# A change to a kernel

A Trainium2 kernel in raw Bass. Each change is traced through the code before it is run; then its result is given, and at the end why.

## The inputs

From the reference program:

~~~python
kernel_name = 'mk_hybrid_d1_jaxref_r8_8b4b0c'
~~~

The reference program's inputs, by name, type and shape:

~~~text
L0_attn_a_query: float32 [4, 512, 256]
L0_attn_a_key: float32 [2, 256, 256]
L0_attn_a_value: float32 [2, 256, 256]
L0_attn_a_Wqkv: float32 [768, 256]
L0_attn_a_Wproj: float32 [256, 256]
L0_attn_a_bproj: float32 [256]
L0_attn_b_Wq: float32 [256, 2048]
L0_attn_b_Wk: float32 [256, 2048]
L0_attn_b_Wv: float32 [256, 2048]
L0_attn_b_Wb: float32 [256, 16]
L0_attn_b_bb: float32 [16]
L0_attn_b_Wg: float32 [256, 2048]
L0_attn_b_Wo: float32 [2048, 256]
L0_attn_b_qconv_w: float32 [2048, 4]
L0_attn_b_qconv_b: float32 [2048]
L0_attn_b_kconv_w: float32 [2048, 4]
L0_attn_b_kconv_b: float32 [2048]
L0_attn_b_qn_w: float32 [128]
L0_attn_b_qn_b: float32 [128]
L0_attn_b_kn_w: float32 [128]
L0_attn_b_kn_b: float32 [128]
L0_ffn_w1: float32 [256, 256]
L0_ffn_w3: float32 [256, 256]
L0_ffn_w2: float32 [256, 256]
L0_ffn_wr: float32 [8, 256]
~~~

## The kernel

This version passes the check below. Parts that the changes do not touch are left out, as marked.

~~~python
from contextlib import ExitStack
import concourse.bass as bass
from concourse import mybir
F32 = mybir.dt.float32
F32R = mybir.dt.float32r
ALU = mybir.AluOpType
ACT = mybir.ActivationFunctionType
AX = mybir.AxisListType
P = 128
EPS = 1e-5
NB, SEQ, D = 4, 512, 256
KD = D // P
NT = NB * SEQ // P
TPB = SEQ // P
NH, HN = 16, 16
SLOT = 32
HPG = P // HN
STACK = 3 * HN
HALF_ROWS = 64
SOFT_SCALE = float(HN) ** -0.5
NE = 8
LH, DK, TAPS = 16, 128, 4
LATER = TPB - 1
KEEP = SEQ + LATER * P
def f32(ap):
    return ap.bitcast(F32)
def split_passes(hi_a, lo_a, hi_b, lo_b):
    return ((hi_a, hi_b), (hi_a, lo_b), (lo_a, hi_b))
class Steps:
    pass
def layer_norm(nc, ctx, semaphore, tag, x_tok, ident, xn_hi, xn_lo, xt, tiles, group, depth=2, shared=None):
    cols, turns = group * P, len(xt) if xt else 1
    def sb(name, shape):
        return ctx.enter_context(nc.sbuf_tensor(f"ln_{name}_{tag}", shape, F32))
# ... lines 35 to 37 left out
    stats_done, aggregated, half_set, eps_added, rstd_ready, normed, transposed, hi_done, lo_done = (
        semaphore(f"ln_{s}_{tag}") for s in ("stats_done", "aggregated", "half_set", "eps_added", "rstd_ready",
                                             "normed", "transposed", "hi_done", "lo_done"))
# ... lines 41 to 44 left out
    def statistics(dve, g):
        for n in range(g * group, (g + 1) * group):
            dve.bn_stats(stats[:, n, :], x_tok[:, n, :]).then_inc(stats_done, 1)
        for n in range(g * group, (g + 1) * group):
            dve.wait_ge(stats_done, n + 1)
            dve.bn_aggr(mean_var[:, n, :], stats[:, n, :]).then_inc(aggregated, 1)
    def constants(pool):
        pool.memset(minus_half[:], -0.5).then_inc(half_set, 1)
        pool.wait_ge(half_set, 1)
    def deviations(pool, g):
        c = slice(g * group, (g + 1) * group)
        pool.wait_ge(aggregated, (g + 1) * group)
        pool.tensor_scalar(var_eps[:, c], mean_var[:, c, 1], EPS, None, ALU.add).then_inc(eps_added, 1)
        pool.wait_ge(eps_added, g + 1)
        pool.tensor_tensor(rstd[:, c], var_eps[:, c], minus_half[:], ALU.pow).then_inc(rstd_ready, 1)
    def normalise(dve, g):
        dve.wait_ge(rstd_ready, g + 1)
        if g >= depth:
            dve.wait_ge(transposed, KD * (g - depth + 1))
        for t in range(group):
            n = g * group + t
            dve.tensor_scalar(xn[:, g % depth, t, :], x_tok[:, n, :], mean_var[:, n, 0:1], rstd[:, n:n + 1],
                              ALU.subtract, ALU.mult).then_inc(normed, 1)
    def turn(pe, g, k, bank):
        for t in range(group):
            last = pe.transpose(bank[:, t * P:(t + 1) * P], xn[:, g % depth, t, k * P:(k + 1) * P], ident[:])
        last.then_inc(transposed, 1)
# ... lines 72 to 78 left out
    def transpose(pe, g, banks=None):
        banks = banks or xt[g % turns]
        if g >= turns:
            pe.wait_ge(lo_done, KD * (g - turns + 1))
        for t in range(group):
            pe.wait_ge(normed, g * group + t + 1)
            for k in range(KD):
                last = pe.transpose(banks[k][:, t * P:(t + 1) * P], xn[:, g % depth, t, k * P:(k + 1) * P], ident[:])
                if t == group - 1:
                    last.then_inc(transposed, 1)
    def high_parts(act, g, banks=None):
        for k in range(KD):
            high(act, g, k, (banks or xt[g % turns])[k][:])
    def low_parts(dve, g, banks=None):
        for k in range(KD):
# ... lines 94 to 99 stand in the diff
    return steps
def softmax_attention(nc, semaphore, x, w_qkv, w_stack, loads, bias_rows, x_tok, xn_hi, xn_lo, ident, ctx_tok, norm_tiles):
    groups = NB * KD
    tiles_per_group = HPG * TPB
    quads = HPG // 4
    chunks = quads * TPB
# ... lines 106 to 109 left out
    TURNS = 3
    with ExitStack() as ctx:
        def sb(name, shape, dt=F32):
            return ctx.enter_context(nc.sbuf_tensor(name, shape, dt))
        def psum(name, shape):
            return ctx.enter_context(nc.psum_tensor(name, shape, F32))
        def sem(name):
            return semaphore(name)
        w_raw = ctx_tok[:].rearrange("p b t d -> p (b t d)")[:, 0:KD * 3 * D].rearrange("p (k n) -> p k n", k=KD)
        w_hi = sb("a_w_hi", [P, KD, 3 * D], F32R)
        w_lo = sb("a_w_lo", [P, KD, 3 * D], F32R)
# ... lines 121 to 139 left out
        scores = [psum(f"a_scores{i}", [P, SEQ]) for i in range(TURNS)]
# ... lines 141 to 166 left out
        xt = [[scores_t[1 + k][:] for k in range(KD)]]
        ln = layer_norm(nc, ctx, semaphore, "a", x_tok, ident, xn_hi, xn_lo, xt, NT, TPB, 2, norm_tiles)
        x_loaded = [sem(f"x_loaded{b}") for b in range(NB)]
        w_qkv_loaded, w_loaded, ident_zero, ident_ready, set_up, w_hi_ready, w_lo_ready = (sem(n) for n in (
            "w_qkv_loaded", "w_loaded", "ident_zero", "ident_ready", "set_up", "w_hi_ready", "w_lo_ready"))
# ... lines 172 to 193 left out
        block = ctx.enter_context(nc.Block())
# ... lines 195 to 570 left out
            def normalise(q):
                dve.wait_ge(ctx_t_done, q + 1)
                view = misc[:].rearrange("p (t h e) -> p h t e", t=TPB, h=4)
                dve.reciprocal(rden[:, q % 2, :, :], view[:, :, :, HN]).then_inc(rden_done, 1)
                dve.wait_ge(rden_done, q + 1)
                dve.tensor_tensor(ctx_tok[:, :, :, q * HN:(q + 1) * HN], view[:, :, :, 0:HN],
                                  rden[:, q % 2, :, :].unsqueeze(3).to_broadcast([P, 4, TPB, HN]),
                                  ALU.mult).then_inc(ctx_done, 1)
# ... lines 579 to 631 left out
def project_context(nc, semaphore, w, ctx_tok, ident, x_tok, ln, w_in):
    with ExitStack() as ctx:
        ctx_hi, ctx_lo = (ctx.enter_context(nc.sbuf_tensor(f"p_ctx_{n}", [P, 2, KD, SEQ], F32R)) for n in ("hi", "lo"))
        w_hi, w_lo = (ctx.enter_context(nc.sbuf_tensor(f"p_w_{n}", [P, KD, D], F32R)) for n in ("hi", "lo"))
        turned = [[ctx.enter_context(nc.psum_tensor(f"p_turned{i}{k}", [P, SEQ], F32)) for k in range(KD)]
                  for i in range(2)]
# ... lines 638 to 640 left out
        w_hi_ready, w_lo_ready, turned_done, hi_done, lo_done, acc_done, added = (
            semaphore(s) for s in ("p_w_hi_ready", "p_w_lo_ready", "p_turned_done", "p_hi_done", "p_lo_done",
                                   "p_acc_done", "p_added"))
        block = ctx.enter_context(nc.Block())
        @block.tensor
        def _(pe):
            def turn(b):
                if b >= 2:
                    pe.wait_ge(lo_done, KD * (b - 1))
                for k in range(KD):
                    for t in range(TPB):
                        last = pe.transpose(turned[b % 2][k][:, t * P:(t + 1) * P],
                                            ctx_tok[:, b, t, k * P:(k + 1) * P], ident[:])
                last.then_inc(turned_done, 1)
# ... lines 655 to 677 left out
        def _(act):
            act.activation(w_hi[:], w[:], ACT.Copy).then_inc(w_hi_ready, 1)
            for b in range(NB):
                act.wait_ge(turned_done, b + 1)
                if b >= 2:
                    act.wait_ge(acc_done, 2 * (b - 1))
                for k in range(KD):
                    act.activation(ctx_hi[:, b % 2, k, :], turned[b % 2][k][:], ACT.Copy).then_inc(hi_done, 1)
                if b == 0:
                    act.activation(w_in_hi[:], w_in_raw[:], ACT.Copy).then_inc(w_in_hi_done, 1)
            ln.high_parts(act, 0, turned[0])
        @block.gpsimd
        def _(pool):
            ln.constants(pool)
            for g in range(2):
                ln.deviations(pool, g)
        @block.vector
        def _(dve):
            def low_parts(b):
                for k in range(KD):
                    dve.wait_ge(hi_done, KD * b + k + 1)
                    dve.tensor_tensor(ctx_lo[:, b % 2, k, :], turned[b % 2][k][:], f32(ctx_hi[:, b % 2, k, :]),
                                      ALU.subtract).then_inc(lo_done, 1)
# ... lines 701 to 703 left out
            for b in range(NB):
# ... lines 705 to 715 left out
                elif b == 1:
                    dve.wait_ge(w_in_hi_done, 1)
                    dve.tensor_tensor(w_in_lo[:], w_in_raw[:], f32(w_in_hi[:]), ALU.subtract).then_inc(w_in_lo_done, 1)
                    ln.normalise(dve, 0)
                elif b == 2:
# ... lines 721 to 727 stand in the diff
            return ctx.enter_context(nc.sbuf_tensor(f"f_{name}_{tag}", shape, dt))
        def psum(name, shape):
            return ctx.enter_context(nc.psum_tensor(f"f_{name}_{tag}", shape, F32))
# ... lines 731 to 737 stand in the diff
        masked = sb("masked", [P, NT, NE])
        same = sb("same", [P, NT, NE])
        ranked = sb("ranked", [P, NT, NE])
        top = sb("top", [P, 2, NT])
        first = sb("first", [P, 2, NT])
        chosen = sb("chosen", [P, 2, NT, NE])
        gap = sb("gap", [P, NT])
        ratio = sb("ratio", [P, NT])
# ... lines 746 to 753 stand in the diff
        up = [psum(f"up{i}", [P, SEQ]) for i in range(2)]
        mid = [psum(f"mid{i}", [P, 2, D]) for i in range(2)]
        sums = psum("sums", [P, SEQ])
        rows = sums[0:NE, :]
        turned = psum("turned", [P, (NT + KD) * NE])
        logits_ps = turned[:, 0:NT * NE].rearrange("p (t e) -> p t e", e=NE)
        tail = turned[:, NT * NE:].rearrange("p (k e) -> p k e", e=NE)
        counted, done = (2, 1) if ln else (0, 0)
        ln = ln or layer_norm(nc, ctx, semaphore, tag, x_tok, ident, xn_hi, xn_lo, None, NT, TPB, 2, norm_tiles)
        names = ("rank_set", "router_done", "router_read", "logits_done", "route",
                 "gap_ready", "ratio_ready", "gates_ready", "up_done", "up_read", "mid_done", "mid_read", "acc_done",
                 "summed_ready", "tail_done", "tail_read", "rows_done", "rows_added", "stored", "slots_set", "fold_ready")
# ... lines 766 to 771 stand in the diff
            if ahead:
                ahead.load(sp)
            if out is not None:
                tokens = out.rearrange("b (t p) d -> p (b t) d", p=P)
                sp.dma_start(tokens[:, 1:, :], x_tok[:, 1:, :]).then_inc(stored, 16)
                sp.dma_start(tokens[NE:, 0, :], x_tok[NE:, 0, :]).then_inc(stored, 16)
                sp.wait_ge(rows_added, 1)
                sp.dma_start(tokens[0:NE, 0, :], x_tok[0:NE, 0, :]).then_inc(stored, 16)
                sp.wait_ge(stored, 48)
        @block.gpsimd
        def _(pool):
            if counted == 0:
# ... lines 784 to 789 stand in the diff
            if ahead:
                ahead.split(pool)
        @block.tensor
        def _(pe):
            def router(g):
                tok, j = slice(g * SEQ, (g + 1) * SEQ), 0
                pe.wait_ge(ln.lo_done, KD * (g + 1))
# ... lines 797 to 834 left out
            for g in range(NB + 1):
                if g < NB:
# ... lines 837 to 843 left out
                    if g + 2 < NB:
                        ln.transpose(pe, g + 2, xt)
# ... lines 846 to 851 stand in the diff
                    pe.wait_ge(mid_read, t // 2 + 1)
                j = t % (P // SLOT)
# ... lines 854 to 857 left out
            pe.wait_ge(summed_ready, 1)
            for k in range(KD):
                last = pe.matmul(tail[:, k, :], summed[:, k * P:(k + 1) * P], fold[:], start=True, stop=True)
            last.then_inc(tail_done, 1)
            pe.wait_ge(tail_read, 1)
            for k in range(KD):
                last = pe.matmul(rows[:, 0:D], summed_t[:, k, :], w2[:, k, :], start=(k == 0), stop=(k == KD - 1))
            last.then_inc(rows_done, 1)
        @block.scalar
# ... lines 867 to 872 stand in the diff
                    act.wait_ge(logits_done, g - 1)
                act.activation(logit_rows[:, g % 2, :], rows, ACT.Copy).then_inc(router_read, 1)
# ... lines 875 to 894 left out
        def _(dve):
            for g in range(counted, 2):
                ln.statistics(dve, g)
            for g in range(done, NB):
                ln.normalise(dve, g)
                if g >= done + 1:
                    ln.low_parts(dve, g - 1, xt)
# ... lines 902 to 907 stand in the diff
            dve.wait_ge(rank_set, NE)
# ... lines 909 to 939 left out
            dve.tensor_tensor(weight[:, 1, :], ratio[:], weight[:, 0, :], ALU.mult).then_inc(route, 1)
            dve.wait_ge(route, step + 3)
            for pick in range(2):
                dve.tensor_tensor(gates[:, pick, :, :], chosen[:, pick, :, :],
                                  weight[:, pick, :].unsqueeze(2).to_broadcast(wide), ALU.mult).then_inc(route, 1)
# ... lines 945 to 1039 stand in the diff
    pool.tensor_tensor(w_lo[:, :, part, :], w_raw[:, :, part, :], f32(w_hi[:, :, part, :]),
                       ALU.subtract).then_inc(ready, 1)
def first_head_weights(semaphore, w_raw, w_hi, w_lo, wo_hi, wo_lo, wo_raw, w_heads, others):
    loaded, constants_loaded, hi_done, ready, wo_hi_done, wo_ready = (semaphore(n) for n in (
        "first_loaded", "first_constants_loaded", "first_hi_done", "first_ready", "wo_hi_done", "wo_ready"))
    def load(sp):
        sp.dma_start(w_raw[:], w_heads[0]).then_inc(loaded, 16)
# ... lines 1047 to 1049 left out
    def split(pool):
# ... lines 1051 to 1055 left out
        pool.tensor_scalar(wo_hi[:], wo_raw[:], 1.0, 0.0, ALU.mult, ALU.add).then_inc(wo_hi_done, 1)
        pool.wait_ge(wo_hi_done, 1)
        pool.tensor_tensor(wo_lo[:], wo_raw[:], f32(wo_hi[:]), ALU.subtract).then_inc(wo_ready, 1)
        pool.wait_ge(wo_ready, 1)
# ... lines 1060 to 1066 stand in the diff
    with ExitStack() as ctx:
        def sb(name, shape, dt=F32):
            return ctx.enter_context(nc.sbuf_tensor(f"l_{name}", shape, dt))
        def psum(name, shape=(P, SEQ)):
            return ctx.enter_context(nc.psum_tensor(f"l_{name}", list(shape), F32))
        def sem(name):
            return semaphore(f"l_{name}")
        Q, K, G, V = range(4)
# ... lines 1075 to 1080 stand in the diff
        conv = norm_tiles[-1][:].rearrange("p a t d -> p (a t d)").rearrange("p (a b s) -> p a b s", a=2, b=2)
        stats = sb("stats", [P, 2, 2 * TPB, 6])
        small = sb("small", [P, 8, 2 * TPB])
        scale = sb("scale", [P, 2, 2 * TPB])
        shift = sb("shift", [P, 2, 2 * TPB])
        normed = sb("normed", [P, 2, TPB, DK])
# ... lines 1087 to 1103 stand in the diff
        keep_loaded = [sem(f"keep_loaded{i}") for i in range(2)]
        q_proj, k_proj, g_proj, v_proj = (sem(n) for n in ("q_proj", "k_proj", "g_proj", "v_proj"))
# ... lines 1106 to 1108 left out
        turned, stats_done, norm_done, returned, qk_ready = (
            (sem(f"{n}_q"), sem(f"{n}_k")) for n in ("turned", "stats_done", "norm_done", "returned", "qk_ready"))
# ... lines 1111 to 1119 left out
        block = ctx.enter_context(nc.Block())
        def wait(eng, semaphore, count):
            if not isinstance(count, int) or count > 0:
                eng.wait_ge(semaphore, count)
# ... lines 1124 to 1129 stand in the diff
            return not (isinstance(pair, int) and pair + 1 >= PAIRS)
        def has(u, lag):
            return not isinstance(u, int) or 0 <= u - lag < UNITS
        def steps(step, lags):
# ... lines 1134 to 1137 left out
                step(PAIRS, k, UNITS + k, 0)
# ... lines 1139 to 1148 stand in the diff
                    wait(sp, w_ready, 4 * pair)
                    sp.dma_start(w_raw[:], w_heads[bass.ds(pair + 1, 1)]).then_inc(w_loaded, 16)
            steps(step, 0)
        @block.gpsimd
# ... lines 1153 to 1158 stand in the diff
                for w in range(2):
# ... lines 1160 to 1162 left out
                pool.tensor_tensor(small[:, 2, :], st[:, :, 2], st[:, :, 5], ALU.add).then_inc(stat_step, 1)
# ... lines 1164 to 1191 left out
            def decayed(v, k):
# ... lines 1193 to 1196 left out
                pool.tensor_tensor(k_tok[:], k_tok[:], ends.unsqueeze(2).to_broadcast(wide),
                                   ALU.mult).then_inc(k_decayed, 1)
            def low_weights(pair, of, part):
                wait(pool, w_hi_done, 4 * pair + part + 1)
                pool.tensor_tensor(w_lo[1 - of][:, :, part, :], w_raw[:, :, part, :], f32(w_hi[1 - of][:, :, part, :]),
                                   ALU.subtract).then_inc(w_ready, 1)
            def gated_low(v, k):
                wait(pool, gated_hi_done, v + 1)
                pool.tensor_tensor(gated_lo[:, k % 4, :], gated[:], f32(gated_hi[:, k % 4, :]),
# ... lines 1206 to 1211 stand in the diff
                if has(u, 4):
# ... lines 1213 to 1217 left out
            steps(step, 4)
# ... lines 1219 to 1225 stand in the diff
                                                 xn_hi[:, kd, tok], xn_lo[:, kd, tok]):
                        last = pe.matmul(out[:], lhs, rhs, start=(j == 0), stop=(j == 3 * KD - 1))
# ... lines 1228 to 1234 stand in the diff
                    for kd in range(KD):
                        for lhs, rhs in split_passes(xn_hi[:, kd, tok], xn_lo[:, kd, tok],
# ... lines 1237 to 1241 left out
            def score(t, m):
                tok = slice(t * P, (t + 1) * P)
                return pe.matmul(scores[:, tok], qk[:, 1, m, tok], qk[:, 0, m, tok], start=True, stop=True)
            def turn_tokens(v, k, w):
# ... lines 1246 to 1249 left out
                last.then_inc(turned[w], 1)
            def turn_back(v, w):
                wait(pe, norm_done[w], v + 1)
# ... lines 1253 to 1259 stand in the diff
                    if has(u, 0):
                        if k == 0 and w == 0:
# ... lines 1262 to 1273 stand in the diff
                        wait(pe, qk_ready[w], v + 1)
# ... lines 1275 to 1280 left out
                    kk = (k - 2) % BODY
# ... lines 1282 to 1286 left out
                if has(u, 3):
# ... lines 1288 to 1294 left out
                    for t in range(TPB):
                        tok = slice(t * P, (t + 1) * P)
# ... lines 1297 to 1301 left out
                    last.then_inc(read_out, 1)
# ... lines 1303 to 1308 stand in the diff
                    wait(pe, gated_done, min(v + 3, UNITS) if isinstance(v, int) else v + 3)
                    wait(pe, gated_lo_done, v + 2 - kk % 2)
                    wait(pe, added, v)
                    head = 2 * (pair if k >= 5 else pair - 1)
                    for t in range(2):
                        tok, j = slice((half * 2 + t) * P, (half * 2 + t + 1) * P), 0
# ... lines 1315 to 1325 left out
        def _(act):
# ... lines 1327 to 1337 left out
            def normalise(v, k, w):
                m = k % 2
                wait(act, scales_ready, 2 * v + 2)
                wait(act, returned[w], v)
                if w == 1:
                    wait(act, k_scaled, v)
                for t in range(TPB):
                    j = w * TPB + t
                    last = act.activation(normed[:, w, t, :], turn[w][:, t * P:(t + 1) * P], ACT.Identity,
                                          scale=scale[:, m, j:j + 1], bias=shift[:, m, j:j + 1])
                last.then_inc(norm_done[w], 1)
# ... lines 1349 to 1352 left out
            def norm_affine(v, k, w):
# ... lines 1354 to 1358 left out
                act.activation(qk[:, w, m, :], turn[w][:], ACT.Identity, scale=norm[:, 2 * w:2 * w + 1],
                               bias=norm[:, 2 * w + 1:2 * w + 2]).then_inc(qk_ready[w], 1)
            def gated_high(v, k):
# ... lines 1362 to 1371 stand in the diff
                    tap(pair, k, u, 0)
                if has(u, 2):
                    norm_affine(u - 2, (k - 2) % BODY, 1)
                if has(u, 0):
# ... lines 1376 to 1381 stand in the diff
                    act.activation(gate[:, k % 4, :], proj_gv[:], ACT.Silu).then_inc(gate_act, 1)
                    silu(pair, k, u, 0)
                if has(u, 2):
# ... lines 1385 to 1387 left out
                    act.activation(state[:, k % 2, 0, :], chunks[:, 0:DK], ACT.Copy).then_inc(state_copied, 1)
                if has(u, 0):
                    silu(pair, k, u, 1)
# ... lines 1391 to 1396 stand in the diff
            def convolve(pair, k, u, w, s):
# ... lines 1398 to 1406 left out
            def scan(r):
                for t in range(TPB):
                    tok = slice(t * P, (t + 1) * P)
                    last = dve.tensor_tensor_scan(decay[:, tok], keep[:, r, tok], ident[:], 0.0, ALU.mult, ALU.add)
                return last
            def carry(v, k):
                m = k % 2
                wait(dve, state_copied, v + 1)
                for t in range(1, LATER):
                    if t > 1:
                        wait(dve, state_step, v + 1)
                    end = SEQ + t * P - 1
# ... lines 1419 to 1428 stand in the diff
                                      x_tok[:, n:n + 2, :], ALU.add).then_inc(added, 1)
                if has(u, 0):
                    convolve(pair, k, u, 0, 1)
                    convolve(pair, k, u, 0, 2)
                if has(u, 1):
                    v, m = u - 1, (k - 1) % 2
                    for w in range(2):
                        wait(dve, turned[w], v + 1)
                        wait(dve, scales_ready, 2 * (v - 1))
                        for t in range(TPB):
                            last = dve.bn_stats(stats[:, m, w * TPB + t, :], turn[w][:, t * P:(t + 1) * P])
# ... lines 1440 to 1453 stand in the diff
                    wait(dve, read_out, v + 1)
                    wait(dve, gate_act, v + 1)
                    wait(dve, gated_lo_done, v)
                    dve.tensor_tensor(gated[:], outp[:], gate[:, r, :], ALU.mult).then_inc(gated_done, 1)
                if has(u, 2):
# ... lines 1459 to 1465 stand in the diff
                        values[:, b % 2, 2 * half:2 * half + 2, :].rearrange("p t (e c) -> p t e c", e=2),
# ... lines 1467 to 1472 stand in the diff
                    wait(dve, masked_done, v)
                    wait(dve, k_decayed, v)
                    scan(kk % 2).then_inc(decay_done, 1)
            dve.wait_ge(consts_set, 2)
            steps(step, 7)
def build(nc, x, w_qkv, w_stack, w_proj, b_proj, w_in, w_mid, w_out, w_beta, b_beta, w_heads, w_o, params, norms, k_norms, out):
    keep_rows = nc.dram_tensor("keep_rows", [LH, NB, KEEP], F32, kind="Internal").ap()
    held = []
    def semaphore(name):
        held.append(nc.alloc_semaphore(name))
        return held[-1]
    with ExitStack() as ctx:
        def sb(name, shape, dt=F32, scope=ctx):
            return scope.enter_context(nc.sbuf_tensor(name, shape, dt))
        x_tok = sb("x_tok", [P, NT, D])
        ident = sb("ident", [P, P])
        xn_hi = sb("xn_hi", [P, KD, NB * SEQ], F32R)
        xn_lo = sb("xn_lo", [P, KD, NB * SEQ], F32R)
        ffn = (sb("w_in_hi", [P, KD, D + NE], F32R), sb("w_in_lo", [P, KD, D + NE], F32R), sb("w3", [P, KD, D]),
               sb("w2", [P, KD, D]))
        beta_w = sb("beta_w", [P, KD, LH])
        beta_bias = sb("beta_bias", [LH, 1])
        norm_tiles = tuple(sb(f"ln_{n}", shape) for n, shape in (
            ("stats", [P, NT, 6]), ("mean_var", [P, NT, 2]), ("var_eps", [P, NT]), ("rstd", [P, NT]),
            ("minus_half", [P, TPB]), ("xn", [P, 2, TPB, D])))
        ln_b = layer_norm(nc, ctx, semaphore, "b", x_tok, ident, xn_hi, xn_lo, None, NT, TPB, 2, norm_tiles)
        with ExitStack() as first:
# ... lines 1500 to 1505 left out
            softmax_attention(nc, semaphore, x, w_qkv, w_stack, loads, bias_rows, x_tok, xn_hi, xn_lo, ident, ctx_tok, norm_tiles)
            project_context(nc, semaphore, proj_w, ctx_tok, ident, x_tok, ln_b, (w_in_raw, *ffn[:2]))
        with ExitStack() as second:
            head_raw = sb("head_raw", [P, KD, 4, 2 * DK], scope=second)
            head_hi, head_lo = ([sb(f"head_{n}{i}", [P, KD, 4, 2 * DK], F32R, second) for i in range(2)] for n in ("hi", "lo"))
            wo = sb("wo_hi", [P, LH, D], F32R, second), sb("wo_lo", [P, LH, D], F32R, second)
            k_norm = sb("k_norm", [P, 2, DK], scope=second)
# ... lines 1513 to 1529 stand in the diff
    import concourse.bacc as bacc
# ... lines 1531 to 1566 left out
~~~

## The check

Each version is built for the chip and then run in the instruction-level simulator with its race detector on. The run must end, and the outputs must be finite and agree with the reference within bounds. A version can fail by a data race, a semaphore race, a deadlock, NaN or inf, wrong values, a read of memory that it has not written, or a refusal by the build. The simulator fills memory that was never written with NaN and refuses most reads of bytes that still belong to an earlier tile.

## Change 1, to the kernel above

~~~diff
--- before.py
+++ after.py
@@ -94,6 +94,7 @@
             low(dve, g, k, (banks or xt[g % turns])[k][:])
     steps = Steps()
     steps.statistics, steps.normalise, steps.low_parts, steps.lo_done = statistics, normalise, low_parts, lo_done
+    steps.transposed = transposed
     steps.normed, steps.turn, steps.high, steps.low = normed, turn, high, low
     steps.tile_statistics = tile_statistics
     steps.constants, steps.deviations, steps.transpose, steps.high_parts = constants, deviations, transpose, high_parts
@@ -721,7 +722,7 @@
                     dve.wait_ge(added, 4)
                     ln.statistics(dve, 1)
             ln.low_parts(dve, 0, turned[0])
-def norm_and_ffn(nc, semaphore, tag, weights, xn_hi, xn_lo, ident, x_tok, norm_tiles, ln=None, ahead=None, out=None):
+def norm_and_ffn(nc, semaphore, tag, weights, xn_hi, xn_lo, ident, x_tok, norm_tiles, ln=None, ahead=None, out=None, carried=None):
     w_in_hi, w_in_lo, w3, w2 = weights
     with ExitStack() as ctx:
         def sb(name, shape, dt=F32):
@@ -731,7 +732,12 @@
         def sem(name):
             return semaphore(f"f_{name}_{tag}")
         hidden_t = sb("hidden_t", [P, KD, NB * SEQ])
-        hidden = sb("hidden", [P, NT, D])
+        if carried:
+            hidden, slots, fold, beta_w, beta_hi, beta_lo = carried
+        else:
+            hidden = sb("hidden", [P, NT, D])
+            slots = sb("slots", [P, NT, SLOT])
+            fold = sb("fold", [P, NE])
         logit_rows = sb("logit_rows", [NE, 2, SEQ])
         rank = sb("rank", [P, NE])
         logits = sb("logits", [P, NT, NE])
@@ -746,8 +752,6 @@
         total = sb("total", [P, NT])
         weight = sb("weight", [P, 2, NT])
         gates = sb("gates", [P, 2, NT, NE])
-        slots = sb("slots", [P, NT, SLOT])
-        fold = sb("fold", [P, NE])
         summed = sb("summed", [P, D])
         summed_t = sb("summed_t", [P, KD, NE])
         xt = [psum(f"xt{k}", [P, SEQ]) for k in range(KD)]
@@ -766,6 +770,7 @@
         (rank_set, router_done, router_read, logits_done, route,
          gap_ready, ratio_ready, gates_ready, up_done, up_read, mid_done, mid_read, acc_done,
          summed_ready, tail_done, tail_read, rows_done, rows_added, stored, slots_set, fold_ready) = (sem(n) for n in names)
+        beta_hi_done, beta_lo_done = sem("beta_hi_done"), sem("beta_lo_done")
         block = ctx.enter_context(nc.Block())
         @block.sync
         def _(sp):
@@ -784,6 +789,8 @@
                 ln.constants(pool)
             for g in range(counted, NB):
                 ln.deviations(pool, g)
+            if carried:
+                pool.wait_ge(ln.transposed, KD * (NB - 1))
             pool.memset(slots[:], 0.0).then_inc(slots_set, 1)
             for e in range(NE):
                 pool.memset(rank[:, e:e + 1], float(NE - e)).then_inc(rank_set, 1)
@@ -846,6 +853,8 @@
                 if g >= 1:
                     for half in range(2):
                         middle(2 * (g - 1) + half)
+            if carried:
+                return
             pe.wait_ge(gates_ready, 1)
             for t in range(NT):
                 if t % 2 == 0:
@@ -867,6 +876,8 @@
         def _(act):
             if done == 0:
                 ln.high_parts(act, 0, xt)
+            if carried:
+                act.activation(beta_hi[:], beta_w, ACT.Copy).then_inc(beta_hi_done, 1)
             def copy_logits(g):
                 act.wait_ge(router_done, g + 1)
                 if g >= 2:
@@ -902,6 +913,9 @@
                 if g - done + 2 < NB:
                     ln.statistics(dve, g - done + 2)
             ln.low_parts(dve, NB - 1, xt)
+            if carried:
+                dve.wait_ge(beta_hi_done, 1)
+                dve.tensor_tensor(beta_lo[:], beta_w, f32(beta_hi[:]), ALU.subtract).then_inc(beta_lo_done, 1)
             dve.tensor_reduce(fold[:], ident[:].rearrange("p (j e) -> p e j", e=SLOT)[:, 0:NE, :], AX.X,
                               ALU.add).then_inc(fold_ready, 1)
             dve.wait_ge(logits_done, NB)
@@ -945,95 +959,14 @@
             dve.wait_ge(route, step + 5)
             dve.wait_ge(slots_set, 1)
             dve.tensor_tensor(slots[:, :, 0:NE], gates[:, 0, :, :], gates[:, 1, :, :], ALU.add).then_inc(gates_ready, 1)
+            if carried:
+                return
             dve.wait_ge(acc_done, 1)
             dve.tensor_copy(summed[:], sums[:, 0:D]).then_inc(summed_ready, 1)
             dve.wait_ge(tail_done, 1)
             dve.tensor_copy(summed_t[:], tail).then_inc(tail_read, 1)
             dve.wait_ge(rows_done, 1)
             dve.tensor_tensor(x_tok[0:NE, 0, :], rows[:, 0:D], x_tok[0:NE, 0, :], ALU.add).then_inc(rows_added, 1)
-def norm_and_decay(nc, semaphore, w_beta, bias, xn_hi, xn_lo, ident, x_tok, beta_tok, keep_rows):
-    with ExitStack() as ctx:
-        def sb(name, shape, dt=F32):
-            return ctx.enter_context(nc.sbuf_tensor(f"d_{name}", shape, dt))
-        def sem(name):
-            return semaphore(f"d_{name}")
-        w_hi = sb("w_hi", [P, KD, LH], F32R)
-        w_lo = sb("w_lo", [P, KD, LH], F32R)
-        beta_rows = sb("beta_rows", [LH, NB, SEQ])
-        keep = sb("keep", [LH, NB, KEEP])
-        zeros = sb("zeros", [LH, P])
-        z = [ctx.enter_context(nc.psum_tensor(f"d_z{b}", [LH, SEQ], F32)) for b in range(NB)]
-        turned = ctx.enter_context(nc.psum_tensor("d_turned", [P, NT, LH], F32))
-        xt = [[ctx.enter_context(nc.psum_tensor(f"d_xt{k}", [P, P], F32)) for k in range(KD)]]
-        ln = layer_norm(nc, ctx, semaphore, "c", x_tok, ident, xn_hi, xn_lo, xt, 1, 1)
-        zeros_set, w_hi_ready, w_lo_ready, z_done, beta_done, kept, keep_done, turned_done, copied, written = (
-            sem(n) for n in ("zeros_set", "w_hi_ready", "w_lo_ready", "z_done", "beta_done", "kept", "keep_done", "turned_done",
-                             "copied", "written"))
-        block = ctx.enter_context(nc.Block())
-        order = list(range(1, NB)) + [0]
-        @block.sync
-        def _(sp):
-            for i, b in enumerate(order):
-                sp.wait_ge(keep_done, i + 1)
-                sp.dma_start(keep_rows[:, b, :], keep[:, b, :]).then_inc(written, 16)
-            sp.wait_ge(written, 16 * NB)
-        @block.gpsimd
-        def _(pool):
-            pool.memset(zeros[:], 0.0).then_inc(zeros_set, 1)
-            ln.constants(pool)
-            ln.deviations(pool, 0)
-        @block.tensor
-        def _(pe):
-            def turn(i):
-                pe.wait_ge(beta_done, i + 1)
-                b = order[i]
-                for t in range(TPB):
-                    last = pe.transpose(turned[:, b * TPB + t, :], beta_rows[:, b, t * P:(t + 1) * P],
-                                        ident[0:LH, 0:LH])
-                last.then_inc(turned_done, 1)
-            pe.wait_ge(w_hi_ready, 1)
-            pe.wait_ge(w_lo_ready, 1)
-            for i, b in enumerate(order):
-                if b == 0:
-                    pe.wait_ge(ln.lo_done, KD)
-                tok, j = slice(b * SEQ, (b + 1) * SEQ), 0
-                for k in range(KD):
-                    for lhs, rhs in split_passes(w_hi[:, k, :], w_lo[:, k, :], xn_hi[:, k, tok], xn_lo[:, k, tok]):
-                        last = pe.matmul(z[b][:], lhs, rhs, start=(j == 0), stop=(j == 3 * KD - 1))
-                        j += 1
-                last.then_inc(z_done, 1)
-                if i == 0:
-                    ln.transpose(pe, 0)
-                else:
-                    turn(i - 1)
-            turn(NB - 1)
-        @block.scalar
-        def _(act):
-            act.activation(w_hi[:], w_beta[:], ACT.Copy).then_inc(w_hi_ready, 1)
-            for i, b in enumerate(order):
-                act.wait_ge(z_done, i + 1)
-                act.activation(beta_rows[:, b, :], z[b][:], ACT.Sigmoid, bias=bias[:]).then_inc(beta_done, 1)
-                if i == 0:
-                    ln.high_parts(act, 0)
-        @block.vector
-        def _(dve):
-            dve.wait_ge(w_hi_ready, 1)
-            dve.tensor_tensor(w_lo[:], w_beta[:], f32(w_hi[:]), ALU.subtract).then_inc(w_lo_ready, 1)
-            ln.statistics(dve, 0)
-            ln.normalise(dve, 0)
-            ln.low_parts(dve, 0)
-            for i, b in enumerate(order):
-                dve.wait_ge(beta_done, i + 1)
-                dve.tensor_scalar(keep[:, b, 0:SEQ], beta_rows[:, b, :], -1.0, 1.0, ALU.mult, ALU.add).then_inc(kept, 1)
-                dve.wait_ge(kept, i + 1)
-                if i == 0:
-                    dve.wait_ge(zeros_set, 1)
-                for t in range(1, TPB):
-                    last = dve.tensor_tensor_scan(keep[:, b, SEQ + (t - 1) * P:SEQ + t * P], keep[:, b, t * P:(t + 1) * P],
-                                                  zeros[:], 1.0, ALU.mult, ALU.add)
-                last.then_inc(keep_done, 1)
-            dve.wait_ge(turned_done, NB)
-            dve.tensor_copy(beta_tok[:], turned[:]).then_inc(copied, 1)
 def split_head_weights(pool, w_raw, w_hi, w_lo, part, hi_done, count, ready):
     pool.tensor_scalar(w_hi[:, :, part, :], w_raw[:, :, part, :], 1.0, 0.0, ALU.mult, ALU.add).then_inc(hi_done, 1)
     pool.wait_ge(hi_done, count)
@@ -1060,7 +993,8 @@
     steps = Steps()
     steps.load, steps.split = load, split
     return steps
-def linear_attention(nc, semaphore, head_weights, w_heads, wo, par, norm, k_norm, xn_hi, xn_lo, ident, beta_tok, keep_rows, x_tok, norm_tiles):
+def linear_attention(nc, semaphore, head_weights, w_heads, wo, par, norm, k_norm, xn_hi, xn_lo, ident, beta_tok, keep_rows,
+                     x_tok, norm_tiles, carried, beta_bias, w2):
     PAIRS, BODY = LH // 2, 2 * NB
     UNITS = PAIRS * BODY
     PAIR = 2 * DK
@@ -1075,6 +1009,9 @@
         SPLIT_AT = range(3, 7)
         w_raw, w_hi, w_lo = head_weights
         wo_hi, wo_lo = wo
+        gated_hi = sb("gated_hi", [P, 4, SEQ], F32R)
+        gated_lo = sb("gated_lo", [P, 4, SEQ], F32R)
+        state = sb("state", [P, 2, LATER, DK])
         minus_half = sb("minus_half", [P, 2 * TPB])
         quarter = sb("quarter", [P, 2 * TPB])
         keep = sb("keep", [P, 2, KEEP])
@@ -1087,17 +1024,33 @@
         qk = sb("qk", [P, 2, 2, SEQ])
         k_tok = sb("k_tok", [P, LATER, DK])
         q_late = sb("q_late", [P, 2, LATER * P])
-        state = sb("state", [P, 2, LATER, DK])
         decay = sb("decay", [P, SEQ])
         masked = sb("masked", [P, 2, SEQ])
         gate = sb("gate", [P, 4, SEQ])
         values = sb("values", [P, 2, TPB, PAIR])
-        gated_hi = sb("gated_hi", [P, 4, SEQ], F32R)
-        gated_lo = sb("gated_lo", [P, 4, SEQ], F32R)
+        hidden, slots, fold, _, beta_hi, beta_lo = carried
         gated = sb("gated", [P, SEQ])
+        spare = hidden[0:LH].rearrange("p t d -> p (t d)").rearrange("p (r s) -> p r s", s=SEQ)
+        summed = normed[:, 0, 0:KD, :]
+        summed_t = normed[:, 1, 0, 0:KD * NE].rearrange("p (k e) -> p k e", e=NE)
+        beta_rows = {1: gated[0:LH, :], **{b: spare[:, i + 5, :] for i, b in enumerate((2, 3, 0))}}
+        kept = {b: (masked[0:LH] if b == 1 else spare[:, 2:4, :]).rearrange("p a s -> p (a s)")[:, 0:KEEP]
+                for b in range(NB)}
+        zeros = ident[0:LH, LH:LH + 1].to_broadcast([LH, P])
         proj_q, proj_k, proj_gv, turn_q, turn_k, scores, chunks, outp = (psum(n) for n in (
             "proj_q", "proj_k", "proj_gv", "turn_q", "turn_k", "scores", "chunks", "outp"))
         proj = (proj_q, proj_k)
+        tail = chunks[:, SEQ - KD * NE:].rearrange("p (k e) -> p k e", e=NE)
+        rows = outp[0:NE, 0:D]
+        ln_xt = [scores[:, 0:P], chunks[:, 0:P]]
+        beta_order = list(range(1, NB)) + [0]
+        beta_bank = {1: scores, 2: outp, 3: chunks, 0: scores}
+        ln = layer_norm(nc, ctx, semaphore, "c", x_tok, ident, xn_hi, xn_lo, [ln_xt], 1, 1, 1, (
+            *norm_tiles[:4], norm_tiles[4][:, 0:1], q_late[:, 0, 0:D].rearrange("p (a t d) -> p a t d", a=1, t=1)))
+        sums_done, summed_ready, tail_done, tail_read, rows_done, rows_added = (sem(n) for n in (
+            "sums_done", "summed_ready", "tail_done", "tail_read", "rows_done", "rows_added"))
+        beta_z, beta_done, kept_first, kept_done, written, beta_turned, beta_copied = (sem(n) for n in (
+            "beta_z", "beta_done", "kept_first", "kept_done", "written", "beta_turned", "beta_copied"))
         turn = (turn_q, turn_k)
         w_loaded, consts_set, w_hi_done, w_ready = (sem(n) for n in (
             "w_loaded", "consts_set", "w_hi_done", "w_ready"))
@@ -1124,6 +1077,8 @@
         def wait_apart(eng, semaphore, count):
             wait(eng, semaphore, count)
             eng.nop(nofuse=True)
+        def batch_of(k):
+            return beta_order[k // 2]
         def keep_count(pair, k, lag):
             return 16 * (NB * (pair if k >= lag else pair - 1) + (k - lag) % BODY // 2 + 1)
         def has_next(pair):
@@ -1139,10 +1094,16 @@
         @block.sync
         def _(sp):
             def step(pair, k, u, of):
+                b, e = batch_of(k), k % 2
+                if u in (0, 2, 3, 4):
+                    n = max(u - 1, 0)
+                    wait(sp, kept_done, n + 1)
+                    sp.dma_start(keep_rows[:, beta_order[n], :], kept[beta_order[n]]).then_inc(written, 16)
                 wait(sp, decay_done, u - 1)
                 wait(sp, q_decayed, u - 1)
                 wait(sp, state_done, u - 1)
-                b, e = k // 2, k % 2
+                if pair == 0 and e == 0:
+                    wait(sp, written, 16 * (k // 2 + 1))
                 row = keep_rows[bass.ds(2 * pair + e, 1), b, :]
                 sp.dma_start(keep[:, k % 2, :], row.to_broadcast([P, KEEP])).then_inc(keep_loaded[k % 2], 16)
                 if k == 1 and has_next(pair):
@@ -1153,6 +1114,7 @@
         def _(pool):
             pool.memset(minus_half[:], -0.5).then_inc(consts_set, 1)
             pool.memset(quarter[:], 0.25).then_inc(consts_set, 1)
+            ln.constants(pool)
             def scales(v, k):
                 i = k % 2
                 st = stats[:, i]
@@ -1206,6 +1168,8 @@
                                    ALU.subtract).then_inc(gated_lo_done, 1)
             pool.wait_ge(consts_set, 2)
             def step(pair, k, u, of):
+                if u == 1:
+                    ln.deviations(pool, 0)
                 if has(u, 2):
                     late_rows(u - 2, (k - 2) % BODY, keep_count(pair, k, 2))
                     decayed(u - 2, (k - 2) % BODY)
@@ -1219,7 +1183,7 @@
         @block.tensor
         def _(pe):
             def project(out, part, k, of):
-                b, e = k // 2, k % 2
+                b, e = batch_of(k), k % 2
                 tok, ch, j = slice(b * SEQ, (b + 1) * SEQ), slice(e * DK, (e + 1) * DK), 0
                 for kd in range(KD):
                     for lhs, rhs in split_passes(w_hi[of][:, kd, part, ch], w_lo[of][:, kd, part, ch],
@@ -1228,7 +1192,7 @@
                         j += 1
                 return last
             def project_values(k, of):
-                b, half = k // 2, k % 2
+                b, half = batch_of(k), k % 2
                 for t in range(2):
                     n = b * TPB + half * 2 + t
                     tok, j = slice(n * P, (n + 1) * P), 0
@@ -1253,7 +1217,40 @@
                 for t in range(TPB):
                     last = pe.transpose(turn[w][:, t * P:(t + 1) * P], normed[:, w, t, :], ident[:])
                 last.then_inc(returned[w], 1)
+            def project_beta(b):
+                tok, j = slice(b * SEQ, (b + 1) * SEQ), 0
+                for kd in range(KD):
+                    for lhs, rhs in split_passes(beta_hi[:, kd, :], beta_lo[:, kd, :], xn_hi[:, kd, tok], xn_lo[:, kd, tok]):
+                        last = pe.matmul(beta_bank[b][0:LH, :], lhs, rhs, start=(j == 0), stop=(j == 3 * KD - 1))
+                        j += 1
+                last.then_inc(beta_z, 1)
+            def turn_beta(b, bank):
+                wait(pe, beta_done, beta_order.index(b) + 1)
+                for t in range(TPB):
+                    n = b * TPB + t
+                    last = pe.transpose(bank[:, n * LH:(n + 1) * LH], beta_rows[b][:, t * P:(t + 1) * P], ident[0:LH, 0:LH])
+                last.then_inc(beta_turned, 1)
+            def sum_gated():
+                groups = P // SLOT
+                for t in range(NT):
+                    at = t % groups * SLOT
+                    last = pe.matmul(outp[at:at + SLOT, 0:D], slots[:, t, :], hidden[:, t, :], start=(t < groups),
+                                     stop=(t >= NT - groups))
+                last.then_inc(sums_done, 1)
+            def fold_sums():
+                wait(pe, summed_ready, 1)
+                wait(pe, beta_copied, 1)
+                for kd in range(KD):
+                    last = pe.matmul(tail[:, kd, :], summed[:, kd, :], fold[:], start=True, stop=True)
+                last.then_inc(tail_done, 1)
+            def expert_rows():
+                wait(pe, tail_read, 1)
+                for kd in range(KD):
+                    last = pe.matmul(rows, summed_t[:, kd, :], w2[:, kd, :], start=(kd == 0), stop=(kd == KD - 1))
+                last.then_inc(rows_done, 1)
             def step(pair, k, u, of):
+                if u == 0:
+                    project_beta(1)
                 for w in range(2):
                     if has(u, 2):
                         turn_back(u - 2, w)
@@ -1262,12 +1259,30 @@
                             wait(pe, w_ready, 4 * pair)
                         wait(pe, conv_sem[w], u)
                         project(proj[w], w, k, of).then_inc(proj_sem[w], 1)
+                    if u == 0 and w == 0:
+                        turn_beta(1, chunks)
+                if u == 0:
+                    sum_gated()
                 if has(u, 1):
                     for w in range(2):
                         turn_tokens(u - 1, (k - 1) % BODY, w)
+                if u == 1:
+                    ln.transpose(pe, 0)
                 if has(u, 0):
                     wait(pe, values_done, u)
                     project(proj_gv, G, k, of).then_inc(g_proj, 1)
+                if u == 0:
+                    fold_sums()
+                if u == 1:
+                    wait(pe, rows_added, 1)
+                    project_beta(2)
+                    wait(pe, ln.lo_done, KD)
+                    project_beta(3)
+                if u == 2:
+                    for b in beta_order[1:]:
+                        turn_beta(b, outp)
+                if u == 3:
+                    wait(pe, beta_copied, 3)
                 if has(u, 2):
                     v, m = u - 2, k % 2
                     for w in range(2):
@@ -1303,6 +1318,10 @@
                 if has(u, 0):
                     wait(pe, gate_act, u + 1)
                     project_values(k, of).then_inc(v_proj, 1)
+                if u == 0:
+                    expert_rows()
+                if u == 1:
+                    project_beta(0)
                 if has(u, 5):
                     v, kk = u - 5, (k - 5) % BODY
                     w, half = kk // 2, kk % 2
@@ -1362,10 +1381,17 @@
                 wait(act, gated_done, v + 1)
                 wait(act, out_done, v - 2 - k % 2)
                 act.activation(gated_hi[:, k % 4, :], gated[:], ACT.Copy).then_inc(gated_hi_done, 1)
+            def sigmoid(b):
+                wait(act, beta_z, beta_order.index(b) + 1)
+                act.activation(beta_rows[b], beta_bank[b][0:LH, :], ACT.Sigmoid, bias=beta_bias[:]).then_inc(beta_done, 1)
             def step(pair, k, u, of):
                 before = (u - 1, (k - 1) % BODY)
+                if u == 0:
+                    sigmoid(1)
                 if has(u, 2):
                     norm_affine(u - 2, (k - 2) % BODY, 0)
+                if u == 6:
+                    wait(act, written, 16 * NB)
                 if has(u, 4):
                     gated_high(u - 4, (k - 4) % BODY)
                 if has(u, 0):
@@ -1376,6 +1402,8 @@
                     tap(pair, k, u, 1)
                 if k in SPLIT_AT and has_next(pair):
                     high_weights(pair, of, k - SPLIT_AT[0])
+                if u == 1:
+                    ln.high_parts(act, 0)
                 if has(u, 0):
                     wait(act, g_proj, u + 1)
                     wait(act, gated_done, u - 3)
@@ -1391,6 +1419,9 @@
                 if has(u, 1):
                     normalise(*before, 0)
                     normalise(*before, 1)
+                if u == 1:
+                    for b in beta_order[1:]:
+                        sigmoid(b)
             steps(step, 4)
         @block.vector
         def _(dve):
@@ -1419,10 +1450,32 @@
                     dve.scalar_tensor_tensor(state[:, m, t, :], state[:, m, t - 1, :], keep[:, m, end:end + 1],
                                              chunks[:, t * DK:(t + 1) * DK], ALU.mult,
                                              ALU.add).then_inc(state_done if t == LATER - 1 else state_step, 1)
+            def keep_of(b):
+                i = beta_order.index(b)
+                wait(dve, beta_done, i + 1)
+                wait(dve, written, 16 * i)
+                dve.tensor_scalar(kept[b][:, 0:SEQ], beta_rows[b], -1.0, 1.0, ALU.mult, ALU.add).then_inc(kept_first, 1)
+                wait(dve, kept_first, i + 1)
+                for t in range(1, TPB):
+                    last = dve.tensor_tensor_scan(kept[b][:, SEQ + (t - 1) * P:SEQ + t * P], kept[b][:, t * P:(t + 1) * P],
+                                                  zeros, 1.0, ALU.mult, ALU.add)
+                last.then_inc(kept_done, 1)
+            def copy_beta(bank, first, count):
+                cols = slice(first * LH, (first + count) * LH)
+                dve.tensor_copy(beta_tok[:, first:first + count, :].rearrange("p t h -> p (t h)"),
+                                bank[:, cols]).then_inc(beta_copied, 1)
             def step(pair, k, u, of):
+                if u == 0:
+                    keep_of(1)
+                    wait(dve, beta_turned, 1)
+                    copy_beta(chunks, TPB, TPB)
+                if u == 1:
+                    ln.normalise(dve, 0)
+                if u in (2, 3, 4):
+                    keep_of(beta_order[u - 1])
                 if has(u, 6):
                     v, kk = u - 6, (k - 6) % BODY
-                    n = (kk // 2) * TPB + 2 * (kk % 2)
+                    n = batch_of(kk) * TPB + 2 * (kk % 2)
                     wait(dve, out_done, v + 1)
                     wait(dve, added, v - 2)
                     dve.tensor_tensor(x_tok[:, n:n + 2, :], outp[:].rearrange("p (t d) -> p t d", t=2),
@@ -1440,14 +1493,29 @@
                         last.then_inc(stats_done[w], 1)
                 if has(u, 0):
                     convolve(pair, k, u, 0, 3)
+                if u == 0:
+                    wait(dve, sums_done, 1)
+                    dve.tensor_copy(summed, outp[:, 0:D].rearrange("p (k c) -> p k c", k=KD)).then_inc(summed_ready, 1)
+                if u == 1:
+                    ln.low_parts(dve, 0)
+                if has(u, 0):
                     convolve(pair, k, u, 1, 1)
                     convolve(pair, k, u, 1, 2)
                     convolve(pair, k, u, 1, 3)
+                if u == 0:
+                    wait(dve, tail_done, 1)
+                    dve.tensor_copy(summed_t, tail).then_inc(tail_read, 1)
+                if u == 2:
+                    wait(dve, beta_turned, NB)
+                    copy_beta(outp, 2 * TPB, 2 * TPB)
+                    copy_beta(outp, 0, TPB)
                 if has(u, 2):
                     v = u - 2
                     wait(dve, decay_done, v + 1)
                     wait(dve, read_out, v - 1)
                     wait(dve, scored, v + 1)
+                    if v == 0:
+                        wait(dve, written, 16)
                     dve.tensor_tensor(masked[:, k % 2, :], scores[:], decay[:], ALU.mult).then_inc(masked_done, 1)
                 if has(u, 3):
                     v, r = u - 3, (k - 3) % 4
@@ -1459,7 +1527,7 @@
                     carry(u - 2, k)
                 if has(u, 0):
                     b, half = k // 2, k % 2
-                    n = b * TPB + 2 * half
+                    n = batch_of(k) * TPB + 2 * half
                     wait(dve, v_proj, u + 1)
                     wait(dve, read_out, u - half - 2)
                     dve.tensor_tensor(
@@ -1467,6 +1535,11 @@
                         proj_gv[:].rearrange("p (t e c) -> p t e c", t=2, e=2),
                         beta_tok[:, n:n + 2, bass.ds(2 * pair, 2)].unsqueeze(3).to_broadcast([P, 2, 2, DK]),
                         ALU.mult).then_inc(values_done, 1)
+                if u == 0:
+                    wait(dve, rows_done, 1)
+                    dve.tensor_tensor(x_tok[0:NE, 0, :], rows, x_tok[0:NE, 0, :], ALU.add).then_inc(rows_added, 1)
+                    wait(dve, rows_added, 1)
+                    ln.statistics(dve, 0)
                 if has(u, 1):
                     v, kk = u - 1, (k - 1) % BODY
                     wait(dve, keep_loaded[kk % 2], keep_count(pair, k, 1))
@@ -1513,17 +1586,20 @@
             par = sb("par", [P, LH, 2 * (TAPS + 1)], scope=second)
             norm = sb("norm", [P, 4], scope=second)
             beta_tok = sb("beta_tok", [P, NT, LH], scope=second)
-            with nc.sbuf_tensor("wo_raw", [P, LH, D], F32) as wo_raw:
+            slots = norm_tiles[5][:, 0, 2:4, :].rearrange("p t d -> p (t d)").rearrange("p (t e) -> p t e", e=SLOT)
+            beta_hi = sb("beta_hi", [P, KD, LH], F32R, second)
+            with nc.sbuf_tensor("hidden", [P, NT, D], F32) as hidden, nc.sbuf_tensor("beta_lo", [P, KD, LH], F32R) as beta_lo, \
+                    nc.sbuf_tensor("wo_raw", [P, LH, D], F32) as wo_raw:
+                carried = (hidden, slots, beta_tok[:, 0, 0:NE], beta_w[:], beta_hi, beta_lo)
                 ahead = first_head_weights(semaphore, head_raw, head_hi[0], head_lo[0], *wo, wo_raw, w_heads,
                                            ((par[:], params), (norm[:], norms),
                                             (k_norm[:], k_norms.to_broadcast([P, 2, DK])), (wo_raw[:], w_o)))
-                norm_and_ffn(nc, semaphore, "b", ffn, xn_hi, xn_lo, ident, x_tok, norm_tiles, ln_b, ahead)
+                norm_and_ffn(nc, semaphore, "b", ffn, xn_hi, xn_lo, ident, x_tok, norm_tiles, ln_b, ahead, carried=carried)
             nc.clear_and_free_semaphores(held)
             nc.all_engine_barrier()
             held.clear()
-            norm_and_decay(nc, semaphore, beta_w, beta_bias, xn_hi, xn_lo, ident, x_tok, beta_tok, keep_rows)
             linear_attention(nc, semaphore, (head_raw, head_hi, head_lo), w_heads, wo, par, norm, k_norm, xn_hi, xn_lo, ident, beta_tok,
-                             keep_rows, x_tok, norm_tiles)
+                             keep_rows, x_tok, norm_tiles, carried, beta_bias, ffn[3])
         norm_and_ffn(nc, semaphore, "d", ffn, xn_hi, xn_lo, ident, x_tok, norm_tiles, out=out)
 def kernel(**inputs):
     import numpy as np
~~~

### Trace

1. Hunks in order.
- `steps.transposed` is exposed.
- `norm_and_ffn` gains `carried`, which supplies `hidden, slots, fold, beta_w, beta_hi, beta_lo`.
- With `carried`: Pool waits `transposed` at 6; ACT and DVE split beta's weights; PE and DVE return before the expert tail.
- `norm_and_decay` is removed.
- In `linear_attention`, `gated_hi`, `gated_lo` and `state` become the first allocations.
- Expert tail, layer norm "c" and beta work move into steps u=0..4, on banks `scores`, `chunks`, `outp`.
- Batches run in order 1, 2, 3, 0.
- `build` holds `hidden` and `beta_lo` in a scope closed before `linear_attention`.

2. Slots in block "b". `slots` is `norm_tiles[5][:, 0, 2:4, :]`, 512 elements = 16*32, so the shape fits. It lies in xn half 0, used by g=0 and g=2. Is g=2 read out before the memset? Each group raises `transposed` by KD=2, so 6 means groups 0, 1 and 2 are transposed. g=3 writes half 1. `ln.deviations` precedes the new Pool wait, so no cycle forms. `pool.wait_ge(ln.transposed, KD * (NB - 1))` closes this.

3. Beta split. `beta_hi` is written by ACT, and DVE reads it after `dve.wait_ge(beta_hi_done, 1)`. `beta_w`'s load wait is in lines left out; the removed block waited for none of it either, so that wait stands earlier, but its exact place is not printed.

4. Freed tiles. `hidden` is 16*256*4 = 16384 B. `gated_hi` and `gated_lo` are 8192 B each, and `beta_lo` (128 B) would then fall on the start of `state`, if the allocator reuses the freed space in order. `gated_hi` is the first sb call there. Are the old bytes overwritten before their reads? `sum_gated` reads `hidden` at u=0. The first new writes there are sigmoids of batches 2, 3, 0, after `beta_z` 2; PE's `project_beta(2)` follows `wait(pe, rows_added, 1)`, hence follows the sums. `state` is first written at u=2, while ACT passed `beta_z` 4 at the end of u=1. Ordered.

5. Rows inside `hidden`. `spare` rows 0..3 are `gated_hi` slots, 4..7 `gated_lo` slots. `kept` for 2, 3, 0 is rows 2-3, 1024 elements against KEEP = 896. `gated_hi` slot 2 is first written for v=2 at u=6, behind `wait(act, written, 16 * NB)`. `beta_rows` are rows 5, 6, 7; `gated_lo` slot 1 is written for v=1, after `gated_done` from DVE at u=4, past `keep_of(2)` and `beta_turned` 4. Row 7 is read by `keep_of(0)` at u=4; slot 3 is v=3, whose `gated` comes at u=6. Those reuses hold.

6. `kept[1]` lies in `masked`, `beta_rows[1]` in `gated`. `masked` is first written at u=2 after `wait(dve, written, 16)`. `gated` is first written at u=3, after DVE took `beta_turned` 1 and `kept_first` 1.

7. `written`. SP issues at u=0, 2, 3, 4 with n=0, 1, 2, 3. Could two DMAs share the count in flight? `keep_of` with i=1, 2, 3 first waits 16, 32, 48, so each DMA lands before the next `kept_done`. Row loads wait 16, 32, 48, 64 at k=0, 2, 4, 6, matching batches 1, 2, 3, 0. One in flight at a time.

8. u=0 by hand. PE `project_beta(1)` into `scores`; ACT sigmoid; PE projects q, then `turn_beta(1, chunks)` at columns 64..127; DVE copies and raises `beta_copied` to 1; PE projects k and runs `sum_gated` on `outp`, four quadrants each with its own start at t=0..3. DVE copies `summed`; `fold_sums` waits `summed_ready` and `beta_copied` 1, then writes `chunks` 496..511. `expert_rows` waits `tail_read`; DVE adds after `rows_done`. ACT's taps need only q and k projections already issued, and `v_proj` precedes `expert_rows`. No cycle.

9. `slots` overlaps `conv[:, 0, 1, :]` (elements 512..1023). Would a u=0 tap write it during `sum_gated`? The index order in `tap` is not printed. If the first axis is w, as in `qk[:, w, m, :]`, this is q of an odd unit, written at u=1 after PE's second q projection. The deciding line is left out, so no fault can be based on it.

10. u=1. DVE ends u=0 with statistics; Pool's `deviations` is first in its step; DVE normalises into `q_late`; PE transposes into `scores` and `chunks`, both read out (`beta_done` 1, `tail_read`). `project_beta(3)` waits `lo_done` 2, so `chunks` and `scores` are free for batches 3 and 0. PE raises `g_proj` before this wait, while ACT reaches `high_parts` before its `g_proj` wait and needs only taps. DVE `low_parts` comes before k's convolution. It drains. Only tile 0 changed, and batch 0 is projected at k=6, after the new xn.

11. u=2. `turn_beta` for 2, 3, 0 fills `outp` after `beta_done` 2..4, which also frees `chunks` and `scores` for the ordinary work. DVE copies twice (`beta_copied` 3); PE takes that at u=3 before `read_out`'s matmuls. `fold`, in `beta_tok` tile 0, is overwritten only now, after its u=0 reader.

12. Same-engine hazard: DVE copies `beta_tok` at u=2, then `values` reads tiles 8, 9 without waiting on `beta_copied`. The Trainium skill's Vector page warns that a DVE read-after-write needs more than program order. `carry` stands between and, for t=2, runs `wait(dve, state_step, v + 1)`, raised by a DVE instruction issued later than the copies on what the skill calls a strict FIFO queue. At u=0 `tail_done` comes from PE past `beta_copied` 1. Both reads are covered.

13. Scratch and operands. `summed` and `summed_t` lie in `normed`, first written by ACT after `scales_ready` 2, which needs DVE's u=1 statistics, after `rows_done`. `zeros` is `ident[0:16, 16:17]`, zero in all those rows. `q_late` is reused at u=2, after the transposed reads that ACT waited for. PSUM is touched only by PE, ACT and DVE, with fp32. Two-input DVE operands start at partition 0.

14. Step tests. `u == 0` and `u in (...)` with a register u rest on unseen expression behaviour; the existing `has` shows that early units are Python integers. Extra semaphores replace those of the removed block in that phase.

15. Weighing: no fault follows from printed lines. The riskiest access is the read of freed `hidden` in `sum_gated`, closed against overwriting by `wait(pe, rows_added, 1)`. Remaining doubt lies in allocation order, `conv`'s indexing and register comparison. The forecast is a pass.

Verdict before the run: it passes the check (chance of passing: 71 in 100).

### Result

The version passed the check. It also gave the right result on a Trainium2 chip.

## Why change 1 passed

A near version failed with a data race:

~~~text
PsumBankConflict: PSUM bank conflict (core 0): Activation READ(l_scores) and the earlier PE WRITE(l_scores) both use PSUM bank 5, partitions 0-31, and nothing orders them: the earlier instruction is PE instruction #1510 and engine Activation is only synchronized with PE instructions through #1509.
Prior Instruction I-7113 :  PE Matmult out=[dt.float32@l_scores_set+128:[[512, 128], [1, 128]]] in=[dt.float32@ident_set:[[128, 128], [1, 128]], dt.float32@l_q_late_set+128:[[768, 128], [1, 128]]] start_tensor_calc=True stop_tensor_calc=True is_transpose=True tile_size=(128, 128) tile_position=(0, 0)  update:S[ln_transposed_c]++1
[cut]
~~~

From that version to this one:

~~~diff
--- before.py
+++ after.py
@@ -1043,5 +1043,5 @@
         tail = chunks[:, SEQ - KD * NE:].rearrange("p (k e) -> p k e", e=NE)
         rows = outp[0:NE, 0:D]
-        ln_xt = [scores[:, k * P:(k + 1) * P] for k in range(KD)]
+        ln_xt = [scores[:, 0:P], chunks[:, 0:P]]
         beta_order = list(range(1, NB)) + [0]
         beta_bank = {1: scores, 2: outp, 3: chunks, 0: scores}
@@ -1276,6 +1276,7 @@
                 if u == 1:
                     wait(pe, rows_added, 1)
-                    for b in (2, 3):
-                        project_beta(b)
+                    project_beta(2)
+                    wait(pe, ln.lo_done, KD)
+                    project_beta(3)
                 if u == 2:
                     for b in beta_order[1:]:
@@ -1321,5 +1322,4 @@
                     expert_rows()
                 if u == 1:
-                    wait(pe, ln.lo_done, KD)
                     project_beta(0)
                 if has(u, 5):
~~~

The near version broke in layer norm "c" at u=1. With a group of one tile, `ln.transpose(pe, 0)` issues two transposes back to back and raises `transposed` after each. `ln.high_parts(act, 0)` can therefore start on k=0 while PE is still writing k=1.

In the near version both halves lay in `scores`. Its message names PE #1510 writing `l_scores_set+128`, which is k=1, with Activation synchronised only through #1509, likely the k=0 transpose. ACT's wait is in a left-out line. The columns are disjoint, but the bank and partitions 0-31 are the same. The PSUM skill page says two engines must be kept apart by bank and quadrant, not by address.

`ln_xt = [scores[:, 0:P], chunks[:, 0:P]]` gives each half its own bank. ACT on k=0 then no longer meets PE on k=1. It likely also separates DVE's low part of k=0 from ACT's high part of k=1; the message does not name that pair.

Moving a half into `chunks` creates a new duty, because batch 3 also projects into `chunks`. `wait(pe, ln.lo_done, KD)`, now before `project_beta(3)`, holds PE until both low parts are done. It still covers `project_beta(0)` into `scores`. The near version on a chip: not run.

The trace in hindsight. The forecast was right. Step 10 decided it, but only in part. It found that `scores` and `chunks` are read out before the transposes, and that `project_beta(3)` waits for `lo_done` 2. It did not ask why the two halves need two banks, with ACT reading k=0 during PE's k=1, which is the real risk.



Step 9 rested on the unprinted index order in `tap`, step 4 on allocation order, step 3 on an unseen load wait, and step 14 on register comparison. The pass shows that the simulator met no fault from these; it does not confirm the reasons guessed. The right result on the chip is reported separately.

To carry over. To carry over: when a pipelined transpose signals each half separately and its outputs are moved to borrowed PSUM, check that the halves lie in different banks or that waits keep PE's write of one half apart from the reads of the other and also keep one engine's reads of one half apart from another engine's reads of the other, and that the next writer of each bank waits for the last reader.
